# Image block: normalised 3x3 convolution, Fourier mixing, FP8 feed-forward layer

A Trainium2 kernel in Tile, and a series of changes to it. Each change is traced through the code, then its result is given.

For each image the kernel runs a normalised 3x3 convolution (as a transform over four-row tiles), a two-stage Fourier mixing with per-channel complex weights, and a feed-forward layer in FP8. `plan` puts every step of every image into one list, `order`, with a position of `8 * b + when` plus shifts from `SHIFT`, and `run` emits the steps in sorted order, so that several images overlap. TensorE multiplies into PSUM tags "a", "q", "c" and "b"; ScalarE and VectorE evacuate and combine; DMA queues move tokens and the two DRAM intermediates `da` and `de`. Rotating tiles come from pools with a slot count per tag, while `img`, `xas`, `ys`, `ss` and `hqs` are fixed buffers that are reused. Dependencies between accesses are tracked in emission order and enforced by generated semaphores.

## The inputs

The reference program's inputs, by name, type and shape:

~~~text
x: float32 [32, 56, 56, 96]
L0_conv_ln_w: float32 [96]
L0_conv_ln_b: float32 [96]
L0_conv_w_in: float32 [96, 384]
L0_conv_b_in: float32 [384]
L0_conv_conv_w: float32 [3, 3, 192, 96]
L0_conv_conv_b: float32 [96]
L1_attn_w1: float32 [192, 96]
L1_attn_bn1_gamma: float32 [192]
L1_attn_bn1_beta: float32 [192]
L1_attn_bn1_mean: float32 [192]
L1_attn_bn1_var: float32 [192]
L1_attn_r: float32 [192, 192]
L1_attn_i: float32 [192, 192]
L1_attn_rb: float32 [192]
L1_attn_ib: float32 [192]
L1_attn_w2: float32 [96, 192]
L1_attn_bn2_gamma: float32 [96]
L1_attn_bn2_beta: float32 [96]
L1_attn_bn2_mean: float32 [96]
L1_attn_bn2_var: float32 [96]
L1_ffn_W1: float32 [384, 96]
L1_ffn_b1: float32 [384]
L1_ffn_W2: float32 [96, 384]
L1_ffn_b2: float32 [96]
~~~

## The kernel

This version passes the check below.

~~~python
from contextlib import ExitStack, contextmanager
import numpy as np
import concourse.bass as bass
import concourse.tile as tile
from concourse import mybir
from concourse.masks import make_identity
from concourse._compat import with_exitstack
from concourse.hw_specs import TRN2Spec
F32 = mybir.dt.float32
F16 = mybir.dt.float16
F8 = mybir.dt.float8e5
AF = mybir.ActivationFunctionType
ALU = mybir.AluOpType
AX = mybir.AxisListType
C = 96
HW = 56
N = HW * HW
N2, NT1 = 28, 112
HP = 64
BANK = 512
NQ = HP + HW
NP = 28
PG = 4
NS = NP // PG
UNITS = ((0, 8), (8, 16), (16, 24), (24, 28))
H = 192
FF = 384
WG, WC = HW // 4, 6
PAIRS = ((1, 3), (2, 4), (0, 5))
G4 = 4
NG = N2 // G4
EPS = 1e-5
LN_CHUNKS = ((0, 8), (8, 16), (16, 24), (24, 28))
NT, CT = 4, N2 // 4
CB, NR = 32, 3
ROWS4 = (2, 3, 0, 1)
SLOT = {i: k for k, i in enumerate(ROWS4)}
HALVES = ((0, 4), (4, NG))
ORDER = [CT * t + g for g in range(NG) for t in range(NT)]
LN_W, LN_B, B_IN, BN1, BN2, NPAR = 0, 1, 2, 4, 12, 16
RD, IDG, RB, IB = range(4)
SHIFT = {
    "back": 0.016, "back_end": -0.049, "conv_end": 0.319, "conv_end:2:1": 0.035, "conv_first": 0.24,
    "conv_first:0": -0.152, "conv_last": 0.284, "conv_part": 0.25, "conv_part:1:0": -1.292, "conv_part:2:1": 0.03,
    "conv_tokens": 0.24, "conv_tokens:0:1": -0.118, "conv_tokens:1": -0.08, "deviation": 0.071,
    "deviation:1": -0.023, "fetch": 0.364, "fetch_a": 0.059, "fetch_a:3": 0.296, "fetch_a:4": 0.619,
    "fetch_a:5": 0.174, "fetch_y": 0.167, "fetch_y:6": 1.932, "ffn_end": -0.036, "ffn_end:5": 0.211,
    "ffn_first": -0.312, "ffn_first:0:1": 0.338, "ffn_first:1": 0.027, "ffn_first:2": 0.021,
    "ffn_first:2:1": -0.304, "ffn_first:3:2": -0.175, "ffn_middle": -0.085, "ffn_middle:1:1": -0.102,
    "ffn_middle:2": 0.023, "ffn_middle:5": -0.011, "ffn_middle:6": -0.156, "ffn_middle:6:2": 0.223,
    "ffn_second": -0.087, "ffn_second:2": 0.003, "ffn_start": -0.085, "forth": 0.014, "forth:0": 0.016,
    "forth:5:0": 0.224, "forth:5:1": -0.073, "forth_a": 0.013, "load": 0.179, "make_image": 0.24,
    "make_image:0:4": 0.012, "norm_b": 0.24, "normal": 0.071, "normal:1:0": -0.209, "normal:2:2": 0.065,
    "normal:6:0": -0.106, "second": 0.046, "second_back": 0.046, "second_back:0:0": -0.061, "second_back:1": -0.034,
    "second_back:2:2": 0.039, "second_parts:0:0": -0.03, "second_parts:1:0": -0.059, "second_parts:1:2": 0.22,
    "second_parts:2:1": 0.016, "second_parts:2:2": 0.11, "second_relus": -0.027, "second_relus:0:0": 0.092,
    "second_relus:0:1": -0.147, "second_relus:1:1": 0.116, "second_relus:1:2": 0.038, "second_relus:2:0": 0.003,
    "second_w2": 0.046, "second_w2:2": 0.01, "store": -0.085, "store:3": 0.36, "store:4": 0.04, "store:6": -0.25,
    "store_a": 0.016, "store_a:2": 0.657, "store_back": 0.077, "store_back:1:2": -0.126, "store_back:2": 0.123,
    "take_in": 0.376, "tokens_a": 0.014,
}
def shifts(name, args):
    return [name] + [f"{name}:{':'.join(map(str, args[: n + 1]))}" for n in range(len(args))]
def width(p):
    return HW + (p < UNITS[0][1])
def first(p):
    return 2 * (HW * p + min(p, UNITS[0][1]))
@with_exitstack
def hybrid_kernel(ctx: ExitStack, tc: tile.TileContext, x, par, spar, cpar, w_in, conv_w, w1, w2, fw1, fb1, fw2, fb2, fa, fb, ib, ia, rows, ones6, out):
    nc = tc.nc
    nb = x.shape[0]
    const = ctx.enter_context(tc.tile_pool(name="const", bufs=1))
    ident = const.tile([128, 128], F32, name="ident")
    make_identity(nc, ident)
    ident8 = const.tile([NQ, 2, HW], F8, name="ident8")
    nc.vector.tensor_copy(ident8, ident[:NQ].rearrange("p (h q) -> p h q", h=2)[:, :, :HW], saturate=False)
    mhalf = const.tile([NQ, N2], F32, name="mhalf")
    nc.gpsimd.memset(mhalf, -0.5)
    fa_sb = const.tile([NQ, HP], F32, name="fa_sb")
    ia_sb = const.tile([NQ + 1, HP], F32, name="ia_sb")
    fb_sb = const.tile([112, first(NP)], F32, name="fb_sb")
    ib_sb = const.tile([114, NP, 112], F32, name="ib_sb")
    par_sb = const.tile([C, NPAR], F32, name="par_sb")
    spar_sb = const.tile([128, 2, 4], F32, name="spar_sb")
    cpar_sb = const.tile([128, NR], F32, name="cpar_sb")
    wv = const.tile([C + 1, WC, 3, C], F32, name="wv")
    w1a = const.tile([C + 1, H], F32, name="w1a")
    w2x = const.tile([128, C], F32, name="w2x")
    w2y = const.tile([128, 2, C], F32, name="w2y")
    w1q = const.tile([C, FF], F8, name="w1q")
    w2q = const.tile([128, 3, C], F8, name="w2q")
    b1q = const.tile([128, 3], F32, name="b1q")
    b2q = const.tile([NQ, G4, C], F16, name="b2q")
    img = const.tile([C + 1, HW + 2, WC, WG], F32, name="img")
    rows_sb = const.tile([NQ, 2 * WC * WG], F32, name="rows_sb")
    xas = [const.tile([NQ, 8, C], F32, name=f"xa{i}") for i in range(2)]
    ys = [const.tile([NQ + 1, 2, 2, 2, C], F32, name=f"y{i}") for i in range(2)]
    ss = [const.tile([128, CT, 2, HP], F32, name=f"s{i}") for i in range(2)]
    hqs = [const.tile([128, 3, G4, 2, HP], F8, name=f"hq{i}") for i in range(2)]
    scal = const.tile([128, 3, 2], F32, name="scal")
    b18 = const.tile([128, 3], F8, name="b18")
    b28 = const.tile([NQ, C], F8, name="b28")
    xnp = ctx.enter_context(tc.tile_pool(name="xnp", bufs=2))
    sums = ctx.enter_context(tc.tile_pool(name="sums", bufs=8))
    stp = ctx.enter_context(tc.tile_pool(name="stp", bufs=3))
    psum = ctx.enter_context(tc.tile_pool(name="psum", bufs=1, space=bass.MemoryType.PSUM))
    psq = ctx.enter_context(tc.tile_pool(name="psq", bufs=2, space=bass.MemoryType.PSUM))
    def sums_of(st, t):
        for j in range(0, t.shape[1], 2):
            nc.vector.bn_stats(
                st[:, j : j + 2].rearrange("p j s -> p (j s)"), t[:, j : j + 2, :C].rearrange("p j c -> p c j")
            )
    def powers(st, kind, name):
        n = st.shape[1]
        var = stp.tile([NQ, n], F32, tag=f"var{kind}", name=f"var_{name}")
        nc.vector.tensor_scalar(var, st[:, :, 2], 1.0 / C, EPS, ALU.mult, ALU.add)
        rs = sums.tile([NQ, n], F32, tag=f"rs{kind}", name=f"rs_{name}")
        nc.gpsimd.tensor_tensor(rs, var, mhalf[:, :n], ALU.pow)
        return var, rs
    def stats(t, kind, b, i):
        name = f"{kind}_{b}_{i}"
        st = stp.tile([NQ, t.shape[1], 3], F32, tag=f"st{kind}", name=f"st_{name}")
        sums_of(st, t)
        return st[:, :, 1], *powers(st, kind, name)
    def to_channels(xs, b, g, kind):
        rows, n = xs.shape[2], NT1 if xs.dtype == F8 else NQ
        ps = psum.tile([rows, G4, n], F32, tag="a", bufs=2, name=f"tp_{kind}_{b}_{g}")
        for j in range(G4):
            if xs.dtype == F8:
                nc.tensor.matmul(ps[:, j, :], xs[:, j, :], ident8.rearrange("p h q -> p (h q)"), start=True, stop=True)
            else:
                nc.tensor.transpose(ps[:, j, :], xs[:, j, :], ident[:NQ, :NQ])
        return ps
    def image(xa, b, g):
        for t0 in (0, 2):
            ps = psq.tile([C, 2, 2, WC * WG], F32, tag="q", name=f"im_{b}_{g}_{t0}")
            for j in range(2):
                nc.tensor.matmul(ps[:, j], xa[:, t0 + j, :], rows_sb, start=True, stop=True)
            j0 = 1 + CT * t0 + g
            at = img[:C, j0]
            part = tuple(at.ap[0])
            to = bass.AP(at.tensor, at.offset, [part, (CT * WC * WG, 2), (N2 * WC * WG, 2), (1, WC * WG)])
            nc.scalar.copy(to, ps)
    def together(products, begin=True):
        for i, (to, lhs, rhs) in enumerate(products):
            if begin and i == 0:
                nc.tensor.matmul(to, lhs, rhs, start=True, stop=True)
                continue
            with tc.high_priority():
                tc.keep_in_program_order(nc.tensor.matmul(to, lhs, rhs, start=True, stop=True))
    def columns(k, at):
        a = img[:, at : at + CT + N2, k, :]
        part = tuple(a.ap[0])
        return bass.AP(a.tensor, a.offset, [part, (WC * WG, CT), (N2 * WC * WG, 2), (1, WG)])
    def conv(s, b, r, part):
        pool, tag = (psum2, "c") if b == 0 and part else (psq, "q")
        ps = s[part] = pool.tile([128, 2, CT, 2, WG], F32, tag=tag, name=f"cv_{b}_{r}_{part}")
        for at, k in enumerate(PAIRS[part]):
            for dx in range(3):
                for t in range(NT):
                    cols = columns(k, CT * t + dx)
                    w = wv[:, k, dx, r * CB : (r + 1) * CB]
                    args = ps[t * CB : (t + 1) * CB, at], w, cols
                    if at + dx + t == 0:
                        nc.tensor.matmul(*args, start=True, stop=False)
                        continue
                    with tc.high_priority():
                        tc.keep_in_program_order(nc.tensor.matmul(*args, start=(dx == 0), stop=(dx == 2)))
        if part == 0:
            m = s["m"] = work.tile([128, 2, CT, 2, WG], F32, tag="m", name=f"m_{b}_{r}")
            nc.scalar.copy(m, s.pop(0))
    def conv_sums(s, b, r):
        m, ps = s.pop("m"), s.pop(1)
        sd = s["sd"] = work.tile([128, 2, 2, CT, 2, WG], F32, tag="sd", name=f"sd_{b}_{r}")
        nc.vector.tensor_tensor(sd[:, 0], m, ps, ALU.add)
        nc.vector.tensor_tensor(sd[:, 1], m, ps, ALU.subtract)
        s["y"] = ss[(b * NR + r) % 2]
        conv_row(s, 1, 1, 2.0)
        conv_row(s, 2, 0, 4.0)
    def conv_row(s, row, at, scale):
        y = s["y"][:, :, :, SLOT[row] * WG : (SLOT[row] + 1) * WG]
        nc.vector.scalar_tensor_tensor(y, s["sd"][:, at, 1], scale, s["sd"][:, at, 0], ALU.mult, ALU.add)
    def conv_silu(s, r):
        sd = s["sd"]
        nc.vector.tensor_tensor(sd[:, :, 0], s.pop(2), sd[:, :, 0], ALU.add)
        conv_row(s, 0, 0, 1.0)
        conv_row(s, 3, 1, 8.0)
        y = s["y"][:, :, :, :HW]
        nc.scalar.activation(y, y, AF.Silu, bias=cpar_sb[:, r : r + 1])
    def to_tokens(s, b, r, half):
        g0, g1 = HALVES[half]
        pool, tag, bufs = (psq, "q", None) if b else (psum, "a", 2)
        pt = pool.tile([NQ, g1 - g0, 128], F32, tag=tag, bufs=bufs, name=f"st_{b}_{r}_{half}")
        for g in range(g0, g1):
            nc.tensor.transpose(pt[:, g - g0, :], s[:, g].rearrange("c h q -> c (h q)")[:, :NQ], ident)
        return pt
    def channels(xs, b, g):
        ps = to_channels(xs, b, g, "n2")
        n2t = w3.tile([C + 1, G4, NQ], F32, tag="n2t", bufs=2, name=f"n2t_{b}_{g}")
        nc.scalar.copy(n2t, ps)
        return n2t
    def product_a(n2t, rs, h, b, g, j2):
        ph = psum2.tile([NQ, 2, H], F32, tag="c", name=f"ph_{b}_{g}_{j2}")
        for j in range(2):
            nc.tensor.matmul(ph[:, j, :], n2t[:, 2 * j2 + j, :], w1a, start=True, stop=True)
        for j in (2 * j2, 2 * j2 + 1):
            nc.scalar.activation(h[:, j], ph[:, j % 2], AF.Relu, scale=rs[:, j : j + 1])
    def transform_a(h, u, b, g):
        pa = psum2.tile([128, 2, BANK], F32, tag="b", bufs=1, name=f"pa_{b}_{g}")[:, :, : 2 * H]
        together(
            [
                (pa[HP * c : HP * (c + 1), r], fa_sb[HP * r : HP * r + HW], h[HP * r : HP * r + HW, 2 * c : 2 * c + 2])
                for c in (1, 0)
                for r in (1, 0)
            ]
        )
        nc.scalar.copy(u.rearrange("m r j c -> m r (j c)"), pa)
    def forward(ats, b, m, u):
        p0, p1 = UNITS[m]
        w = width(p0)
        n = PG if u < 2 else (p1 - p0) // 2
        px = psum2.tile([128, n, 2, w], F32, tag="c", name=f"px_{b}_{m}_{u}")
        for j in range(n):
            for half in range(1 if u < 2 else 2):
                p = p0 + u * PG + j if u < 2 else p0 + half * n + j
                rows = slice(0, 128) if u < 2 else slice(64 * half, 64 * half + 64)
                lhs = ats[p // PG][:, p % PG, :128] if u < 2 else ats[p // PG][:, p % PG, 128:]
                nc.tensor.matmul(px[rows, j], lhs, fb_sb[:, first(p) : first(p + 1)], start=True, stop=True)
        i = int(u == 2)
        idg, ibi = spar_sb[:, i, IDG : IDG + 1], spar_sb[:, i, IB : IB + 1]
        re, im = px[:, :, 0, :], px[:, :, 1, :]
        av = work.tile([128, 3, n, w], F32, tag="av", name=f"av_{b}_{m}_{u}")
        nc.scalar.activation(av[:, 0], im, AF.Abs, scale=idg)
        nc.scalar.activation(av[:, 2], re, AF.Identity, scale=idg, bias=ibi)
        nc.scalar.activation(av[:, 1], re, AF.Relu, scale=scal[:, 0, i : i + 1], bias=scal[:, 1, i : i + 1])
        return px, av
    def parts(px, av, b, m, u):
        i = int(u == 2)
        rd, mrd = spar_sb[:, i, RD : RD + 1], scal[:, 2, i : i + 1]
        re, im = px[:, :, 0, :], px[:, :, 1, :]
        sv = work.tile(list(av.shape), F32, tag="sv", name=f"sv_{b}_{m}_{u}")
        nc.vector.scalar_tensor_tensor(sv[:, 0], re, rd, av[:, 0], ALU.mult, ALU.add)
        nc.vector.scalar_tensor_tensor(sv[:, 1], im, mrd, av[:, 2], ALU.mult, ALU.add)
        nc.scalar.activation(sv[:, 1], sv[:, 1], AF.Relu)
        nc.vector.scalar_tensor_tensor(sv[:, 2], im, rd, av[:, 2], ALU.mult, ALU.add)
        return sv
    def relus(sv, av, gt, u):
        i, n = int(u == 2), av.shape[2]
        rb = spar_sb[:, i, RB : RB + 1]
        nc.vector.scalar_tensor_tensor(gt[:, u, :n, 0, :], sv[:, 0], rb, av[:, 1], ALU.add, ALU.max)
        nc.vector.scalar_tensor_tensor(gt[:, u, :n, 1, :], sv[:, 2], 0.0, sv[:, 1], ALU.max, ALU.subtract)
    def four(m, j0):
        p0, p1 = UNITS[m]
        return [[p0 + half * (p1 - p0) // 2 + j0 + j for j in range(2)] for half in range(2)]
    def product_w2(gt, b, m, j0):
        k = 2 * width(UNITS[m][0])
        pg = psum2.tile([k, 2, 2, C], F32, tag="c", name=f"pg_{b}_{m}_{j0}")
        for j in range(2):
            lhs = gt[:, 2, j0 + j].rearrange("c r k -> c (r k)")
            nc.tensor.matmul(pg[:, :, j, :], lhs, w2y, start=True, stop=False, skip_group_check=True)
            for half in range(2):
                p = four(m, j0)[half][j] - UNITS[m][0]
                lhs = gt[:, p // PG, p % PG].rearrange("c r k -> c (r k)")
                nc.tensor.matmul(pg[:, half, j, :], lhs, w2x, start=False, stop=True, skip_group_check=True)
        gw = work.tile([k, 2, 2, C], F32, tag="gw", name=f"gw_{b}_{m}_{j0}")
        nc.scalar.copy(gw.rearrange("k h j c -> k (h j c)"), pg.rearrange("k h j c -> k (h j c)"))
        return gw
    def inverse(gw, b, m, j0):
        pe = psum2.tile([112, 2, 2, C], F32, tag="c", name=f"pe_{b}_{m}_{j0}")
        for half, ps in enumerate(four(m, j0)):
            for j, p in enumerate(ps):
                nc.tensor.matmul(pe[:, half, j, :], ib_sb[: gw.shape[0], p, :], gw[:, half, j, :], start=True, stop=True)
        es = work.tile([112, 2, 2, C], F32, tag="es", name=f"es_{b}_{m}_{j0}")
        nc.scalar.copy(es.rearrange("k h j c -> k (h j c)"), pe.rearrange("k h j c -> k (h j c)"))
        return es
    def transform_out(y, b, q):
        n = min(2, NG - 2 * q)
        ps = psum2.tile([128, 2, G4, BANK // G4], F32, tag="b", bufs=1, name=f"py_{b}_{q}")[:, :n, :, :C]
        products = []
        for h in range(2):
            for r in reversed(range(n)):
                rows = slice(HP * r, HP * r + HW + 1)
                to = ps[HP * h : HP * (h + 1), r].rearrange("p (i j) c -> p i j c", i=2)
                products.append((to, ia_sb[rows], y[rows, :, h]))
        together(products)
        return ps.rearrange("p r j c -> p (r j) c")
    def ffn_tokens(xs, b, g):
        ps = to_channels(xs, b, g, "n3")
        n3t = work.tile([C, G4 * NT1], F8, tag="n3t", name=f"n3t_{b}_{g}")
        nc.scalar.copy(n3t, ps.rearrange("c j p -> c (j p)"), saturate=False)
        return n3t
    def ffn_in(n3t, b, g, k):
        pf = psum.tile([128, G4 * NT1], F32, tag="a", bufs=2, name=f"pf_{b}_{g}_{k}")
        nc.tensor.matmul(pf, w1q[:, k * 128 : (k + 1) * 128], n3t, start=True, stop=True)
        h1 = w3.tile([128, G4 * NT1], F16, tag="h1", name=f"h1_{b}_{g}_{k}")
        nc.scalar.copy(h1, pf)
        return h1
    def ffn_relu(h1, h2, k):
        nc.vector.tensor_scalar(h2[:, k], h1, b1q[:, k : k + 1], 0.0, ALU.add, ALU.max)
    def ffn_round(h2, b, g):
        hq = hqs[(b * NG + g) % len(hqs)]
        nc.vector.tensor_copy(
            hq.rearrange("k i j h q -> k (i j h) q")[:, :, :HW], h2.rearrange("k i (t q) -> k (i t) q", q=HW), saturate=False
        )
        return hq
    def ffn_out(hq, b, g):
        po = psum2.tile([128, G4, C], F32, tag="c", name=f"po_{b}_{g}")
        for j in range(G4):
            for k in range(3):
                at = hq[:, k, j].rearrange("k h q -> k (h q)")
                nc.tensor.matmul(po[:, j, :], at, w2q[:, k, :], start=(k == 0), stop=(k == 2))
        y1 = work.tile([NQ, G4, C], F16, tag="y1", name=f"y1_{b}_{g}")
        nc.scalar.copy(y1, po[:NQ])
        return y1
    def ffn_add(y1, tg, b, g):
        nc.vector.tensor_tensor(y1, y1, b2q, ALU.add)
        nc.vector.tensor_tensor(tg, tg, y1, ALU.add)
    def in_turn(to, what, early=True):
        load = nc.sync.dma_start(to, what)
        if early:
            tc.keep_in_program_order(load)
    class Image:
        def __init__(self, b):
            self.b = b
            self.tokens = x[b]
            self.result = out[b]
            self.t, self.s, self.n2t, self.h2, self.hq = {}, {}, {}, {}, {}
            self.u, self.at, self.gt, self.gw, self.held = {}, {}, {}, {}, {}
            self.xq, self.xa, self.rs, self.xl, self.y, self.norm = {}, {}, {}, {}, {}, {}
            self.shift = {}
        def hold(self, half):
            n = G4 * (HALVES[half][1] - HALVES[half][0])
            self.t[half] = tpool.tile([NQ, n, C + 1], F32, tag=f"t{half}", name=f"t_{self.b}_{half}")
        def load(self, i):
            if i % 2 == 0:
                self.hold(i // 2)
            j0, j1 = LN_CHUNKS[i]
            in_turn(self.chunk(i)[:, :, :C], self.tokens[:, j0:j1, :], self.b < 3)
        def chunk(self, i):
            j0, j1 = LN_CHUNKS[i]
            return self.t[i // 2][:, i % 2 * 8 : i % 2 * 8 + j1 - j0, :]
        def group(self, g):
            return self.t[g // 4][:, g % 4 * G4 : (g % 4 + 1) * G4, :]
    def fetch(im, i):
        j0, j1 = LN_CHUNKS[i]
        if im.b == 0:
            im.load(i)
            im.xl[i] = im.chunk(i)[:, :, :C]
        else:
            im.xl[i] = xnp.tile([NQ, j1 - j0, C], F32, tag="xl", bufs=3, name=f"xl_{im.b}_{i}")
            in_turn(im.xl[i], im.tokens[:, j0:j1, :], im.b < 3)
    def take_in(im, i):
        xl = im.xl.pop(i)
        n = xl.shape[1]
        _, _, rs = stats(xl, "a", im.b, i)
        im.xa[i] = xas[(im.b * len(LN_CHUNKS) + i) % len(xas)]
        nc.vector.tensor_tensor(im.xa[i][:, :n], xl, rs.unsqueeze(2).to_broadcast([NQ, n, C]), ALU.mult)
    def make_image(im, i, j):
        image(im.xa[i][:, j : j + NT], im.b, (LN_CHUNKS[i][0] + j) // NT)
    def conv_part(im, r, part):
        if part == 0:
            im.s[r] = {}
        conv(im.s[r], im.b, r, part)
    def conv_first(im, r):
        conv_sums(im.s[r], im.b, r)
    def conv_last(im, r):
        conv_silu(im.s[r], r)
    def conv_tokens(im, r, half):
        im.held["st", r, half] = to_tokens(im.s[r]["y"], im.b, r, half)
    def conv_end(im, r, half):
        t = im.t[half][:, :, r * CB : (r + 1) * CB]
        st = im.held.pop(("st", r, half)).rearrange("p j (t c) -> p (j t) c", c=CB)
        nc.vector.tensor_tensor(t, st, t, ALU.add)
    def norm_b(im, i):
        im.rs[i] = stats(im.chunk(i), "b", im.b, i)
    def deviation(im, i):
        _, var, rs = im.rs[i]
        nc.vector.tensor_tensor(im.chunk(i)[:, :, C], var, rs, ALU.mult)
    def tokens_a(im, g):
        im.n2t[g] = channels(im.group(g), im.b, g)
    def forth(im, g, j2):
        rs = im.rs[g // 2][2][:, g % 2 * G4 : (g % 2 + 1) * G4]
        if j2 == 0:
            im.held["h", g] = work.tile([NQ, G4, H], F32, tag="h", name=f"h_{im.b}_{g}")
        product_a(im.n2t[g], rs, im.held["h", g], im.b, g, j2)
    def forth_a(im, g):
        if g == 0:
            im.da = dram.tile([HW, HW, H], F32, tag="da", name=f"da_{im.b}")
        im.u[g] = work.tile([128, 2, 2, H], F32, tag="u", name=f"u_{im.b}_{g}")
        transform_a(im.held.pop(("h", g)), im.u[g], im.b, g)
    def store_a(im, g):
        u = im.u.pop(g).rearrange("m r j c -> m (r j) c")
        for c in range(2):
            to = im.da[(2 * g + c) * G4 : (2 * g + c + 1) * G4].rearrange("n m c -> m n c")
            nc.sync.dma_start(to, u[HP * c : HP * c + HW])
    def fetch_a(im, g):
        if g < NS:
            im.at[g] = w3.tile([112, PG, H], F32, tag="at", name=f"at_{im.b}_{g}")
            rows = im.da.rearrange("n (k p) c -> (n k) p c", p=NP)
            nc.sync.dma_start(im.at[g], rows[:, g * PG : (g + 1) * PG, :])
    def second(im, m, u):
        im.held["px", m, u] = forward(im.at, im.b, m, u)
        if u == 2:
            for g in range(UNITS[m][0] // PG, UNITS[m][1] // PG):
                im.at.pop(g)
    def second_parts(im, m, u):
        px, av = im.held.pop(("px", m, u))
        im.held["sv", m, u] = parts(px, av, im.b, m, u), av
    def second_relus(im, m, u):
        if u == 0:
            w = width(UNITS[m][0])
            im.gt[m] = work.tile([128, 3, PG, 2, w], F32, tag="gt", name=f"gt_{im.b}_{m}")
        relus(*im.held.pop(("sv", m, u)), im.gt[m], u)
    def second_w2(im, m, j0):
        im.gw[m, j0] = product_w2(im.gt[m], im.b, m, j0)
    def second_back(im, m, j0):
        if m + j0 == 0:
            im.de = dram.tile([NP, 112, C], F32, tag="de", name=f"de_{im.b}")
        im.held["es", m, j0] = inverse(im.gw.pop((m, j0)), im.b, m, j0)
    def store_back(im, m, j0):
        p0, p1 = UNITS[m]
        es = im.held.pop(("es", m, j0))
        rows = im.de[p0:p1].rearrange("(h j) m c -> m h j c", h=2)
        for half in range(2):
            nc.sync.dma_start(rows[:, half, j0 : j0 + 2], es[:, half])
    def fetch_y(im, g):
        if g < NG:
            q, r = divmod(g, 2)
            if r == 0:
                im.y[q] = ys[(im.b * ((NG + 1) // 2) + q) % len(ys)]
            rows = im.de.rearrange("p (k n) c -> (p k) n c", n=HW)
            to = im.y[q][HP * r : HP * r + HW].rearrange("p i h j c -> p (i h j) c")
            nc.sync.dma_start(to, rows[:, 2 * g * G4 : 2 * (g + 1) * G4, :])
    def back(im, q):
        im.held["py", q] = transform_out(im.y.pop(q), im.b, q)
    def back_end(im, q):
        t = im.chunk(q)[:, :, :C]
        nc.vector.tensor_tensor(t, im.held.pop(("py", q))[:NQ], t, ALU.add)
        mu, _, rs = stats(im.chunk(q), "c", im.b, q)
        im.norm[q] = mu, None, rs
    def normal(im, g, j):
        i = g // 2
        mu, _, rs = im.norm[i]
        if j == 0:
            im.xq[g] = xnp.tile([NQ, G4, C], F8, tag="xn", bufs=2, name=f"xn_{im.b}_{g}")
            if g % 2 == 0:
                im.shift[i] = stp.tile([NQ, mu.shape[1]], F32, tag="shift", name=f"shift_{im.b}_{i}")
                nc.vector.scalar_tensor_tensor(im.shift[i], mu, -1.0, rs, ALU.mult, ALU.mult)
        xc = im.xq[g]
        for j in (j, j + 1):
            at = g % 2 * G4 + j
            t, scale = im.chunk(i)[:, at, :C], rs[:, at : at + 1]
            if j < 2:
                nc.scalar.activation(
                    xc[:, j], t, AF.Identity, bias=im.shift[i][:, at : at + 1], scale=scale, saturate=False
                )
            else:
                nc.vector.tensor_scalar(
                    xc[:, j], t, mu[:, at : at + 1], scale, ALU.subtract, ALU.mult, saturate=False
                )
    def ffn_start(im, g):
        im.held["n3", g] = ffn_tokens(im.xq.pop(g), im.b, g)
    def ffn_first(im, g, k):
        im.held["h1", g, k] = ffn_in(im.held["n3", g], im.b, g, k)
    def ffn_middle(im, g, k):
        if k == 0:
            im.h2[g] = work.tile([128, 3, G4 * NT1], F16, tag="h2", name=f"h2_{im.b}_{g}")
        ffn_relu(im.held.pop(("h1", g, k)), im.h2[g], k)
        if k == 2:
            im.hq[g] = ffn_round(im.h2.pop(g), im.b, g)
    def ffn_second(im, g):
        im.held["y1", g] = ffn_out(im.hq.pop(g), im.b, g)
    def ffn_end(im, g):
        ffn_add(im.held.pop(("y1", g)), im.group(g)[:, :, :C], im.b, g)
    def store(im, g):
        nc.sync.dma_start(im.result[:, g * G4 : (g + 1) * G4, :], im.group(g)[:, :, :C])
    order = []
    def plan(b):
        im = Image(b)
        def put(when, f, *args):
            when += sum(SHIFT.get(key, 0) for key in shifts(f.__name__, args))
            order.append((8 * b + when, len(order), lambda: f(im, *args)))
        last = b == nb - 1
        CONV, FIRST, BACK, FFN = ALL
        S0, SS = 0, 2
        if nb - 4 < b < nb - 1:
            BACK, FFN = BACK + 0.4, FFN + 0.284
        if last:
            CONV, FIRST, FFN = CONV - 0.074, FIRST - 0.016, FFN - 0.721
            S0, SS = -0.831, 2.033
        back_step, ffn_step = (0.82, 0.962) if last else (0.775, 0.971)
        for i, (j0, j1) in enumerate(LN_CHUNKS):
            at = CONV - 2.485 + 0.531 * i
            ahead = 12 if b == 0 else 2.489 - 0.157 * i
            put(CONV - 7.98 + 0.01 * i if b == 1 else at - ahead, fetch, i)
            put(at - 0.551, take_in, i)
            for j in range(0, j1 - j0, NT):
                put(at + 0.08 * j + 0.08, make_image, i, j)
            put(CONV + (5.967 if b else 5.7) + 1.132 * i, norm_b, i)
            put(FIRST + 2 * i - (0.477 if b else 0.6), deviation, i)
            if b:
                put(CONV - 0.346 + 0.78 * i, load, i)
        for r in range(NR if b else 0):
            at = CONV + 1.91 * r
            for part, when in enumerate((0, 0.139, 1.039)):
                put(at + when, conv_part, r, part)
            put(at + 0.72, conv_first, r)
            put(at + 1.252, conv_last, r)
            for half in range(2):
                put(at + 1.757 + 0.21 * half, conv_tokens, r, half)
                put(at + 1.858 + 0.21 * half, conv_end, r, half)
        if b == 0:
            at = CONV
            for r in range(NR + 1):
                steps = []
                if r < NR:
                    steps += [(conv_part, r, 0), (conv_part, r, 1), (conv_part, r, 2), (conv_first, r)]
                if r:
                    steps += [(conv_tokens, r - 1, 0), (conv_end, r - 1, 0)]
                    steps += [(conv_tokens, r - 1, 1), (conv_end, r - 1, 1)]
                if r < NR:
                    steps += [(conv_last, r)]
                for f, *args in steps:
                    put(at, f, *args)
                    at += 0.214
        for g in range(NG):
            at = FIRST + g
            put(at - 0.407, tokens_a, g)
            for j2 in range(2):
                put(at + 0.065 + 0.371 * j2, forth, g, j2)
            put(at + 0.9, forth_a, g)
            put(at + 1.2, store_a, g)
            at = BACK + back_step * g
            put(max(S0 + 3 * SS + 2 - 0.003, at - 2.5), fetch_y, g)
            if g % 2 == 0:
                put(at + 0.3, back, g // 2)
                put(at + (0.9 if g < NG - 1 else 0.4), back_end, g // 2)
            at = FFN + ffn_step * g
            put(at - 0.797, normal, g, 0)
            put(at - 0.639, normal, g, 2)
            put(at - 0.329, ffn_start, g)
            for k in range(3):
                put(at + 0.336 * k, ffn_first, g, k)
                put(at + 0.336 * k + 0.17, ffn_middle, g, k)
            put(at + 0.96, ffn_second, g)
            put(at + 0.986, ffn_end, g)
            put(at + 1.497, store, g)
        for g in range(NS):
            put(max(FIRST + 7.433, S0 + g - (1.479 if g % 2 else 1.674)), fetch_a, g)
        for m, (p0, p1) in enumerate(UNITS):
            both = p1 - p0 > PG
            for at, u in ((0, 0), (0.606, 1), (1.099, 2)) if both else ((0.088, 0), (0.674, 2)):
                at += S0 + SS * m + (0.125 if m + u == 0 else 0)
                put(at, second, m, u)
                put(at + 0.22, second_parts, m, u)
                put(at + 0.47, second_relus, m, u)
            for j0 in range(0, (p1 - p0) // 2, 2):
                at = S0 + SS * m + (2.024 if both else 1.221) + 0.062 * j0
                put(at, second_w2, m, j0)
                put(at + 0.2, second_back, m, j0)
                put(at + 0.575, store_back, m, j0)
    def load(im, i):
        im.load(i)
    CONV, FIRST, BACK, FFN = -15.042, -8.232, 8.036, 10.805
    ALL = CONV, FIRST, BACK, FFN
    for b in range(nb):
        plan(b)
    order.sort(key=lambda step: step[:2])
    def run(until):
        while order and order[0][0] < until:
            order.pop(0)[2]()
    nc.scalar.dma_start(rows_sb, rows)
    nc.scalar.dma_start(img[C : C + 1], ones6)
    for s in ss:
        nc.gpsimd.memset(s[:, :, :, HW:], 0.0)
    for hq in hqs:
        nc.gpsimd.memset(hq.rearrange("k i j h q -> k (i j h) q")[:, :, HW:], 0.0)
    nc.gpsimd.memset(img[:C, 0], 0.0)
    nc.gpsimd.memset(img[:C, HW + 1], 0.0)
    dram = ctx.enter_context(tc.tile_pool(name="dram", bufs=2, space=bass.MemoryType.DRAM))
    tpool = ctx.enter_context(tc.tile_pool(name="tpool", bufs=4))
    with tc.tile_pool(name="setup", bufs=1) as sp, tc.tile_pool(
        name="setup_ps", bufs=2, space=bass.MemoryType.PSUM
    ) as spp:
        cw = sp.tile([C, 2, 9, C], F32, name="cw")
        for g in range(2):
            nc.scalar.dma_start(cw[:, g], conv_w.rearrange("k (g d) o -> g d k o", g=2)[g])
        order.pop(0)[2]()
        nc.sync.dma_start(par_sb, par)
        win = sp.tile([C, H], F32, name="win")
        nc.sync.dma_start(win, w_in)
        run(CONV - 5)
        centre = const.tile([C, C], F32, name="centre")
        nc.vector.tensor_scalar(centre, ident[:C, :C], -1.0 / C, None, ALU.add)
        diag = sp.tile([C, C + 1], F32, name="diag")
        nc.vector.tensor_scalar(diag[:, :C], centre, par_sb[:, LN_W : LN_W + 1], None, ALU.mult)
        nc.vector.tensor_copy(diag[:, C : C + 1], par_sb[:, LN_B : LN_B + 1])
        wt = sp.tile([C, 2, C + 1], F32, name="wt")
        for g in range(2):
            ps = spp.tile([128, 512], F32, tag="ps", name=f"ps_wt{g}")
            nc.tensor.matmul(ps[:C, : C + 1], win[:, g * C : (g + 1) * C], diag, start=True, stop=True)
            nc.vector.tensor_copy(wt[:, g, :], ps[:C, : C + 1])
            nc.vector.tensor_tensor(
                wt[:, g, C : C + 1], wt[:, g, C : C + 1], par_sb[:, B_IN + g : B_IN + g + 1], ALU.add
            )
        weff = sp.tile([C + 1, 9, C], F32, name="weff")
        for y in range(3):
            ps = spp.tile([128, 512], F32, tag="ps", name=f"ps_we{y}")
            for k in range(3):
                for g in range(2):
                    nc.tensor.matmul(
                        ps[: C + 1, k * C : (k + 1) * C], wt[:, g, :], cw[:, g, 3 * y + k, :], start=(g == 0), stop=(g == 1)
                    )
            nc.scalar.copy(weff[:, 3 * y : 3 * y + 3, :], ps[: C + 1, : 3 * C].rearrange("c (k o) -> c k o", k=3))
        r0, r1, r2 = (weff[:, 3 * y : 3 * y + 3, :] for y in range(3))
        even = [sp.tile([C + 1, 3, C], F32, name=f"even{i}") for i in range(2)]
        for e, (k, s0, s1) in zip(even, ((1, -1.0 / 6, -1.0 / 6), (3, 1.0 / 24, 1.0 / 12))):
            nc.vector.tensor_scalar(e, r0, s0, None, ALU.mult)
            nc.vector.scalar_tensor_tensor(e, r2, s0 if k == 1 else 4 * s0, e, ALU.mult, ALU.add)
        for e, (k, s1) in zip(even, ((1, -1.0 / 6), (3, 1.0 / 12))):
            nc.vector.scalar_tensor_tensor(wv[:, k], r1, s1, e, ALU.mult, ALU.add)
        for e, (k, s1) in zip(even, ((1, -1.0 / 6), (3, 1.0 / 12))):
            nc.vector.scalar_tensor_tensor(wv[:, k + 1], r1, -s1, e, ALU.mult, ALU.add)
        nc.scalar.mul(wv[:, 0], r0, 0.25)
        nc.scalar.copy(wv[:, 5], r2)
        run(CONV)
    work = ctx.enter_context(tc.tile_pool(name="work", bufs=2))
    w3 = ctx.enter_context(tc.tile_pool(name="w3", bufs=3))
    psum2 = ctx.enter_context(tc.tile_pool(name="psum2", bufs=2, space=bass.MemoryType.PSUM))
    spare = {}
    def passing(name, rows, n):
        if not spare:
            spare["t"], spare["at"] = work.tile([128, 3 * PG * 2 * width(0)], F32, tag="gt", name="spare"), 0
        at = spare["at"]
        spare["at"] += n
        return spare["t"][:rows, at : at + n]
    def bn_fold(name, at, n):
        scale, bias = passing(f"s{name}", C, n), passing(f"o{name}", C, n)
        p = par_sb[:, at : at + 4 * n]
        tc.keep_in_program_order(nc.vector.tensor_scalar(scale, p[:, 3 * n : 4 * n], EPS, None, ALU.add))
        nc.gpsimd.tensor_tensor(scale, scale, mhalf[:C, :n], ALU.pow)
        tc.keep_in_program_order(nc.vector.tensor_tensor(scale, scale, p[:, 0:n], ALU.mult))
        tc.keep_in_program_order(nc.vector.tensor_tensor(bias, p[:, 2 * n : 3 * n], scale, ALU.mult))
        tc.keep_in_program_order(nc.vector.tensor_tensor(bias, p[:, n : 2 * n], bias, ALU.subtract))
        return scale, bias
    def bank(name):
        return psum2.tile([128, 384], F32, tag="c", name=f"ps_{name}")
    raw = {}
    def ask_weights():
        raw["w1"] = passing("w1", C, 2 * (C + 1)).rearrange("h (g c) -> h g c", g=2)
        nc.sync.dma_start(raw["w1"][:, :, :C], w1.rearrange("(g h) c -> h g c", g=2))
        nc.sync.dma_start(cpar_sb, cpar)
        nc.sync.dma_start(spar_sb, spar)
        nc.sync.dma_start(fa_sb, fa)
        raw["w2"] = passing("w2", C, 256)
        nc.sync.dma_start(raw["w2"][:, :H], w2)
    def ask_tables():
        in_turn(fb_sb, fb)
    def ask_rest():
        raw["f1"] = passing("f1", 128, 3 * C).rearrange("h (k c) -> h k c", k=3)
        in_turn(raw["f1"], fw1.rearrange("(k h) c -> h k c", k=3))
        raw["f2"] = passing("f2", C, FF)
        in_turn(raw["f2"], fw2)
        raw["b1"], raw["b2"] = passing("b1", 128, 3), passing("b2", NQ, C)
        in_turn(raw["b1"], fb1)
        in_turn(raw["b2"], fb2.partition_broadcast(NQ).squeeze(1))
        in_turn(ia_sb, ia)
        in_turn(ib_sb, ib)
    def make_w1():
        w1s = raw["w1"]
        scale, bias = bn_fold("1", BN1, 2)
        ps = bank("w1")
        for g in range(2):
            tc.keep_in_program_order(nc.vector.tensor_scalar(w1s[:, g, :C], w1s[:, g, :C], scale[:, g : g + 1], None, ALU.mult))
            tc.keep_in_program_order(nc.vector.tensor_copy(w1s[:, g, C : C + 1], bias[:, g : g + 1]))
            nc.tensor.transpose(ps[: C + 1, g * C : (g + 1) * C], w1s[:, g, :], ident[:C, :C])
        tc.keep_in_program_order(nc.vector.tensor_copy(w1a, ps[: C + 1, :H]))
        ps = bank("w1c")
        nc.tensor.matmul(ps[:C, :H], centre, w1a[:C], start=True, stop=True)
        tc.keep_in_program_order(nc.vector.tensor_copy(w1a[:C], ps[:C, :H]))
    def make_w2():
        w2s = raw["w2"]
        scale, bias = bn_fold("2", BN2, 1)
        tc.keep_in_program_order(nc.vector.tensor_scalar(w2s[:, :H], w2s[:, :H], scale, None, ALU.mult))
        tc.keep_in_program_order(nc.vector.tensor_copy(w2s[:, H:], w2s[:, 128:H]))
        nc.gpsimd.memset(w2y, 0.0)
        ps = bank("w2")
        for g in range(2):
            nc.tensor.transpose(ps[:, g * C : (g + 1) * C], w2s[:, g * 128 : (g + 1) * 128], ident[:C, :C])
        tc.keep_in_program_order(nc.vector.tensor_copy(w2x, ps[:, :C]))
        for i in range(2):
            tc.keep_in_program_order(nc.vector.tensor_copy(w2y[64 * i : 64 * i + 64, i, :], ps[64 * i : 64 * i + 64, C : 2 * C]))
        ps = bank("o2")
        nc.tensor.transpose(ps[:1, :C], bias, ident[:C, :C])
        row = passing("row", 1, C)
        tc.keep_in_program_order(nc.vector.tensor_copy(row, ps[:1, :C]))
        for y in ys:
            for r in range(2):
                at = y[HP * r + HW : HP * r + HW + 1].rearrange("p i h j c -> p (i h j) c")
                nc.sync.dma_start(at, row.unsqueeze(1).to_broadcast([1, 2 * G4, C]))
        tc.keep_in_program_order(nc.vector.tensor_scalar(scal[:, 0, :], spar_sb[:, :, RD], 2.0, None, ALU.mult))
        tc.keep_in_program_order(nc.vector.tensor_scalar(scal[:, 1, :], spar_sb[:, :, RB], 2.0, None, ALU.mult))
        tc.keep_in_program_order(nc.vector.tensor_scalar(scal[:, 2, :], spar_sb[:, :, RD], -1.0, None, ALU.mult))
    def make_ffn():
        ps = bank("f1")
        for k in range(3):
            nc.tensor.transpose(ps[:C, k * 128 : (k + 1) * 128], raw["f1"][:, k, :], ident)
        nc.vector.tensor_copy(w1q, ps[:C, :FF], saturate=False)
        ps = bank("f2")
        for k in range(3):
            nc.tensor.transpose(ps[:, k * C : (k + 1) * C], raw["f2"][:, k * 128 : (k + 1) * 128], ident[:C, :C])
        nc.vector.tensor_copy(w2q.rearrange("h k c -> h (k c)"), ps[:, : 3 * C], saturate=False)
        nc.vector.tensor_copy(b18, raw["b1"], saturate=False)
        nc.vector.tensor_copy(b1q, b18)
        nc.vector.tensor_copy(b28, raw["b2"], saturate=False)
        for i in range(G4):
            nc.vector.tensor_copy(b2q[:, i, :], b28)
    for when, f in (
        (CONV + 0.01, ask_weights),
        (CONV + 0.05, make_w1),
        (CONV + 4.3, make_w2),
        (CONV + 6, ask_tables),
        (CONV + 9, ask_rest),
        (-2.5, make_ffn),
    ):
        order.append((when, len(order), f))
    order.sort(key=lambda step: step[:2])
    run(8 * nb + 24)
PLACES = [4 * g + i for i in ROWS4 for g in range(WG)]
COLUMNS = [N2 * h + CT * (2 * c + j) + g for g in range(NG) for c in range(2) for h in range(2) for j in range(2)]
def OUT_SHAPE(nb):
    return nb, NQ, N2, C
def in_places(x):
    nb = x.shape[0]
    y = np.zeros((nb, 2, HP, N2, C), np.float32)
    y[:, :, :HW] = x.reshape(nb, HW, 2, N2, C)[:, PLACES][:, :, :, ORDER].transpose(0, 2, 1, 3, 4)
    return y.reshape(nb, 2 * HP, N2, C)[:, :NQ]
def dft_tables():
    n1, p = np.arange(HW), np.arange(NP)
    th = 2 * np.pi * np.outer(n1, p) / HW
    w = np.stack([np.cos(th), -np.sin(th)], 1)
    w[:, 1, 0] = np.cos(np.pi * n1)
    w = w.reshape(HW, HW)[PLACES]
    fa, ia = np.zeros((NQ, HP)), np.zeros((NQ + 1, HP))
    for r in (0, HP):
        fa[r : r + HW, :HW] = w
        ia[r : r + HW, :HW] = w.reshape(HW, 2, NP).transpose(2, 1, 0).reshape(HW, HW)
        ia[r + HW, :HW] = 1
    n2 = np.array(COLUMNS)
    fb = np.zeros((HW, 2, first(NP)))
    ib = np.zeros((114, NP, 2, HW))
    for p in range(NP):
        f, v = np.zeros((HW, 2, 2, width(p))), np.zeros((2, width(p), 2, HW))
        for at in range(HW + (p == 0)):
            lone, k2 = divmod(at, N2 + 1) if p == 0 else (None, at)
            k = (p if lone is None else N2 * lone) + HW * k2
            ph = 2 * np.pi * (k * n2 % N) / N
            co, si = np.cos(ph) / HW, np.sin(ph) / HW
            if k == 0 or 2 * k == N:
                si = np.zeros(HW)
            once = 0.5 if k == 0 or 2 * k == N else 1.0
            if lone is None:
                f[:, 0, 0, at], f[:, 1, 0, at] = co, si
                f[:, 0, 1, at], f[:, 1, 1, at] = -si, co
                v[0, at, 0], v[1, at, 0] = co, -si
                v[0, at, 1], v[1, at, 1] = si, co
            else:
                f[:, lone, 0, at], f[:, lone, 1, at] = co, -si
                v[0, at, lone], v[1, at, lone] = once * co, -si
        fb[..., first(p) : first(p + 1)] = f.reshape(HW, 2, -1)
        ib[: 2 * width(p), p] = v.reshape(-1, 2, HW)
    sums = np.array(
        [
            [4, 0, -5, 0, 1, 0],
            [0, -4, -4, 1, 1, 0],
            [0, 4, -4, -1, 1, 0],
            [0, -2, -1, 2, 1, 0],
            [0, 2, -1, -2, 1, 0],
            [0, 4, 0, -5, 0, 1],
        ]
    )
    rows = np.zeros((HW, WC, WG))
    ones6 = np.zeros((HW + 2, WC, WG))
    for g in range(WG):
        for i in range(6):
            if 0 <= 4 * g + i - 1 < HW:
                rows[4 * g + i - 1, :, g] = sums[:, i]
                ones6[1 : HW + 1, :, g] += sums[:, i]
    rows2 = np.zeros((NQ, 2, WC * WG))
    for h in range(2):
        rows2[HP * h : HP * h + HW, h] = rows[PLACES].reshape(HW, -1)
    tables = fa, fb.reshape(112, -1), ib.reshape(114, NP, 112), ia, rows2.reshape(NQ, -1), ones6[None]
    return [np.ascontiguousarray(a, np.float32) for a in tables]
WINDOW = (1, 1, 4)
@contextmanager
def short_window():
    E, depth = mybir.EngineType, TRN2Spec.ENG_ISSUE_QUEUE_DEPTH
    TRN2Spec.ENG_ISSUE_QUEUE_DEPTH = depth | dict(zip((E.Activation, E.DVE, E.PE), WINDOW))
    try:
        yield
    finally:
        TRN2Spec.ENG_ISSUE_QUEUE_DEPTH = depth
def kernel(**inputs):
    import concourse.bacc as bacc
    from concourse.bass_utils import run_bass_kernel_spmd
    a = {k: np.asarray(v) for k, v in inputs.items()}
    nb = a["x"].shape[0]
    def halves(v):
        return v.reshape(2, C).T
    par = [a["L0_conv_ln_w"], a["L0_conv_ln_b"], halves(a["L0_conv_b_in"][:H])]
    par += [halves(a[f"L1_attn_bn1_{k}"]) for k in ("gamma", "beta", "mean", "var")]
    par += [a[f"L1_attn_bn2_{k}"] for k in ("gamma", "beta", "mean", "var")]
    spar = [np.diagonal(a["L1_attn_r"]), np.diagonal(a["L1_attn_i"]), a["L1_attn_rb"], a["L1_attn_ib"]]
    spar = [np.stack([v[:128], np.tile(v[128:], 2)], 1) for v in spar]
    fa, fb, ib, ia, rows, ones6 = dft_tables()
    arrays = {
        "x": in_places(a["x"]),
        "par": np.concatenate([v.reshape(C, -1) for v in par], 1),
        "spar": np.stack(spar, 2),
        "cpar": np.tile(a["L0_conv_conv_b"].reshape(NR, 1, CB), (1, NT, 1)).reshape(NR, 128).T,
        "w_in": a["L0_conv_w_in"][:, :H],
        "conv_w": a["L0_conv_conv_w"].reshape(9, H, C),
        "w1": a["L1_attn_w1"],
        "w2": a["L1_attn_w2"],
        "fw1": a["L1_ffn_W1"],
        "fb1": a["L1_ffn_b1"].reshape(3, 128).T,
        "fw2": a["L1_ffn_W2"],
        "fb2": a["L1_ffn_b2"].reshape(1, C),
        "fa": fa,
        "fb": fb,
        "ib": ib,
        "ia": ia,
        "rows": rows,
        "ones6": ones6,
    }
    nc = bacc.Bacc("TRN2", target_bir_lowering=False, num_devices=1, dynamic_dma_scratch_size=1024)
    feed, args = {}, []
    for name, v in arrays.items():
        v = np.ascontiguousarray(v)
        feed[f"in_{name}"] = v
        args.append(nc.dram_tensor(f"in_{name}", v.shape, mybir.dt.from_np(v.dtype), kind="ExternalInput").ap())
    args.append(nc.dram_tensor("out_0", (nb, NQ, N2, C), F32, kind="ExternalOutput").ap())
    with short_window(), tile.TileContext(nc, schedule_with_timeline_sim=True) as tc:
        hybrid_kernel(tc, *args)
    r = run_bass_kernel_spmd(nc, [feed], core_ids=[0])
    out = r.results[0]["out_0"]
    out = np.stack([out[:, :HW], out[:, HP:]], 1)[:, :, np.argsort(PLACES)][:, :, :, np.argsort(ORDER)]
    return out.transpose(0, 2, 1, 3, 4).reshape(nb, HW, HW, C)
~~~

## The check

Each version is built for the chip and then run in the instruction-level simulator with its race detector on. The run must end, and the outputs must be finite and agree with the reference within bounds. A version can fail by a data race (a PSUM bank conflict among them), a semaphore race, a deadlock, NaN or inf, wrong values, a read of memory that it has not written, or a refusal by the build. The simulator fills memory that was never written with NaN and refuses most reads of bytes that still belong to an earlier tile. Tile gives a tile its slot at its first write; tiles of one tag take their slots in the order in which the code first writes them, while other ready work may be reordered; a deadlock over slots is found when the kernel is built.

## Change 1, to the kernel above

This one passes the check and is taken as given; a later change starts from it.

~~~diff
--- before.py
+++ after.py
@@ -40,24 +40,36 @@
 LN_W, LN_B, B_IN, BN1, BN2, NPAR = 0, 1, 2, 4, 12, 16
 RD, IDG, RB, IB = range(4)
 SHIFT = {
-    "back": 0.016, "back_end": -0.049, "conv_end": 0.319, "conv_end:2:1": 0.035, "conv_first": 0.24,
-    "conv_first:0": -0.152, "conv_last": 0.284, "conv_part": 0.25, "conv_part:1:0": -1.292, "conv_part:2:1": 0.03,
-    "conv_tokens": 0.24, "conv_tokens:0:1": -0.118, "conv_tokens:1": -0.08, "deviation": 0.071,
-    "deviation:1": -0.023, "fetch": 0.364, "fetch_a": 0.059, "fetch_a:3": 0.296, "fetch_a:4": 0.619,
-    "fetch_a:5": 0.174, "fetch_y": 0.167, "fetch_y:6": 1.932, "ffn_end": -0.036, "ffn_end:5": 0.211,
-    "ffn_first": -0.312, "ffn_first:0:1": 0.338, "ffn_first:1": 0.027, "ffn_first:2": 0.021,
-    "ffn_first:2:1": -0.304, "ffn_first:3:2": -0.175, "ffn_middle": -0.085, "ffn_middle:1:1": -0.102,
-    "ffn_middle:2": 0.023, "ffn_middle:5": -0.011, "ffn_middle:6": -0.156, "ffn_middle:6:2": 0.223,
-    "ffn_second": -0.087, "ffn_second:2": 0.003, "ffn_start": -0.085, "forth": 0.014, "forth:0": 0.016,
-    "forth:5:0": 0.224, "forth:5:1": -0.073, "forth_a": 0.013, "load": 0.179, "make_image": 0.24,
-    "make_image:0:4": 0.012, "norm_b": 0.24, "normal": 0.071, "normal:1:0": -0.209, "normal:2:2": 0.065,
-    "normal:6:0": -0.106, "second": 0.046, "second_back": 0.046, "second_back:0:0": -0.061, "second_back:1": -0.034,
-    "second_back:2:2": 0.039, "second_parts:0:0": -0.03, "second_parts:1:0": -0.059, "second_parts:1:2": 0.22,
-    "second_parts:2:1": 0.016, "second_parts:2:2": 0.11, "second_relus": -0.027, "second_relus:0:0": 0.092,
-    "second_relus:0:1": -0.147, "second_relus:1:1": 0.116, "second_relus:1:2": 0.038, "second_relus:2:0": 0.003,
-    "second_w2": 0.046, "second_w2:2": 0.01, "store": -0.085, "store:3": 0.36, "store:4": 0.04, "store:6": -0.25,
-    "store_a": 0.016, "store_a:2": 0.657, "store_back": 0.077, "store_back:1:2": -0.126, "store_back:2": 0.123,
-    "take_in": 0.376, "tokens_a": 0.014,
+    "back": 0.027, "back_end": -0.049, "back_end:2": -0.057, "conv_end": 0.41, "conv_end:0:1": 0.519,
+    "conv_first": 0.025, "conv_first:0": 0.17, "conv_first:2": -0.009, "conv_last": 0.264, "conv_last:2": -0.042,
+    "conv_part": 0.279, "conv_part:1:0": -1.292, "conv_part:1:1": 0.088, "conv_part:2:1": 0.03,
+    "conv_tokens": 0.269, "conv_tokens:0:1": -0.118, "conv_tokens:1": -0.08, "conv_tokens:1:0": 0.004,
+    "conv_tokens:2:1": -0.249, "deviation": -0.063, "deviation:1": -0.023, "fetch": 0.436, "fetch:3": 0.682,
+    "fetch_a": 0.033, "fetch_a:3": 0.249, "fetch_a:4": 0.619, "fetch_a:5": 0.174, "fetch_a:6": -0.088,
+    "fetch_y": 0.125, "fetch_y:4": 0.481, "ffn_end": -0.001, "ffn_end:2": 0.033, "ffn_end:3": 0.262,
+    "ffn_end:5": 0.211, "ffn_first": -0.312, "ffn_first:0:1": 0.338, "ffn_first:1": 0.027, "ffn_first:2": 0.021,
+    "ffn_first:2:1": -0.304, "ffn_first:3:2": -0.175, "ffn_first:4:0": 0.003, "ffn_first:4:1": -0.033,
+    "ffn_first:5:1": -0.014, "ffn_first:6:2": 0.067, "ffn_middle": -0.085, "ffn_middle:0:0": 0.081,
+    "ffn_middle:1:1": -0.102, "ffn_middle:2": 0.023, "ffn_middle:2:1": 0.181, "ffn_middle:3:2": -0.003,
+    "ffn_middle:4": -0.145, "ffn_middle:4:0": -0.007, "ffn_middle:5": -0.011, "ffn_middle:6": -0.156,
+    "ffn_middle:6:2": 0.127, "ffn_second": -0.085, "ffn_second:2": 0.064, "ffn_start": -0.085,
+    "ffn_start:0": -0.068, "ffn_start:2": 0.001, "forth": 0.043, "forth:0": 0.016, "forth:2:1": 0.029,
+    "forth:5:0": 0.224, "forth:5:1": -0.073, "forth:6:0": 0.02, "forth_a": 0.042, "forth_a:0": 0.017,
+    "forth_a:3": -0.063, "load": -0.208, "load:2": 0.605, "make_image": 0.171, "make_image:0": 0.002,
+    "make_image:0:4": 0.012, "make_image:1:4": -0.429, "make_image:2": 0.06, "make_image:2:4": 0.003,
+    "norm_b": 0.233, "norm_b:0": -0.002, "norm_b:1": 0.517, "norm_b:2": 0.512, "normal": 0.011, "normal:0:0": 0.097,
+    "normal:1:0": -0.209, "normal:2": 0.035, "normal:2:2": 0.065, "normal:3:0": -0.071, "normal:4:0": -0.167,
+    "normal:5:0": -1.006, "normal:5:2": 0.034, "normal:6": -0.106, "normal:6:0": -0.122, "second": 0.075,
+    "second:2:1": 0.003, "second_back": 0.101, "second_back:0:0": -0.061, "second_back:0:2": 0.036,
+    "second_back:1": -0.034, "second_parts": 0.018, "second_parts:0:1": -0.092, "second_parts:1:0": -0.059,
+    "second_parts:1:2": 0.22, "second_parts:2:2": 0.11, "second_parts:3:2": -0.073, "second_relus:0:0": 0.092,
+    "second_relus:0:1": -0.147, "second_relus:0:2": -0.142, "second_relus:1:0": 0.197, "second_relus:1:1": 0.159,
+    "second_relus:2": 0.163, "second_relus:2:0": 0.058, "second_relus:2:1": 0.051, "second_relus:3:0": 0.049,
+    "second_w2": 0.075, "second_w2:0:0": -0.023, "second_w2:2": 0.01, "store": -0.222, "store:3": 0.041,
+    "store:4": 0.04, "store:6": -0.25, "store_a": -0.165, "store_a:2": 0.657, "store_a:3": 0.064,
+    "store_back": 0.106, "store_back:0": 0.038, "store_back:1:2": -0.126, "store_back:2": 0.123,
+    "store_back:2:0": -0.125, "store_back:2:2": 0.567, "take_in": 0.236, "take_in:0": -0.009, "tokens_a": 0.075,
+    "tokens_a:3": -0.08,
 }
 def shifts(name, args):
     return [name] + [f"{name}:{':'.join(map(str, args[: n + 1]))}" for n in range(len(args))]
~~~

## Change 2, on top of change 1

~~~diff
--- before.py
+++ after.py
@@ -434,7 +434,7 @@
         es = im.held.pop(("es", m, j0))
         rows = im.de[p0:p1].rearrange("(h j) m c -> m h j c", h=2)
         for half in range(2):
-            nc.sync.dma_start(rows[:, half, j0 : j0 + 2], es[:, half])
+            nc.scalar.dma_start(rows[:, half, j0 : j0 + 2], es[:, half])
     def fetch_y(im, g):
         if g < NG:
             q, r = divmod(g, 2)
~~~

The change issues the two DMAs of `store_back`, which write `es` to `im.de`, from the scalar queue in place of the sync queue. Two things are to be checked: whether `fetch_y` on the sync queue reads `im.de` only after both halves have landed, and whether each DMA waits for the `nc.scalar.copy` that fills `es` and is done before that slot is rewritten.

Seven `store_back` steps per image issue 14 DMAs that together write all 28 rows of `im.de`. Each `fetch_y` takes 8 columns from each 56-column half of every one of those rows, so it depends on all 14. The latest `store_back`, `m` 3, is emitted at 7.902 and the earliest `fetch_y` at 8.122; in the last image they are at 7.170 and 7.390. The Trainium skill, "DMA: Bandwidth & Descriptors", states that sharing a queue does not order two DMAs and that only the full semaphore count shows landed data. The tracked read-after-write wait therefore does the ordering, on either queue.

The copy into `es` for (0, 0) is emitted at 2.264 and its DMAs at 2.743; they are tracked readers, so the scalar sequencer waits for the copy to complete. Tag "es" has two slots, released after all accessors. The closest reuse is (3, 0), copied at 7.522 over (2, 0), whose DMAs are emitted at 6.703. The slot of (2, 2), stored at 7.519, is rewritten at 10.264, or 9.433 when the next image is the last. Each rewrite waits on DMAs emitted ahead of it.

Verdict: it passes the check.

Result: the version passed the check.

## Change 3, to the kernel above

~~~diff
--- before.py
+++ after.py
@@ -254,7 +254,7 @@
         return [[p0 + half * (p1 - p0) // 2 + j0 + j for j in range(2)] for half in range(2)]
     def product_w2(gt, b, m, j0):
         k = 2 * width(UNITS[m][0])
-        pg = psum2.tile([k, 2, 2, C], F32, tag="c", name=f"pg_{b}_{m}_{j0}")
+        pg = psum2.tile([k, 2, 2, C], F32, tag="b", name=f"pg_{b}_{m}_{j0}")
         for j in range(2):
             lhs = gt[:, 2, j0 + j].rearrange("c r k -> c (r k)")
             nc.tensor.matmul(pg[:, :, j, :], lhs, w2y, start=True, stop=False, skip_group_check=True)
@@ -266,7 +266,7 @@
         nc.scalar.copy(gw.rearrange("k h j c -> k (h j c)"), pg.rearrange("k h j c -> k (h j c)"))
         return gw
     def inverse(gw, b, m, j0):
-        pe = psum2.tile([112, 2, 2, C], F32, tag="c", name=f"pe_{b}_{m}_{j0}")
+        pe = psum2.tile([112, 2, 2, C], F32, tag="b", name=f"pe_{b}_{m}_{j0}")
         for half, ps in enumerate(four(m, j0)):
             for j, p in enumerate(ps):
                 nc.tensor.matmul(pe[:, half, j, :], ib_sb[: gw.shape[0], p, :], gw[:, half, j, :], start=True, stop=True)
~~~

The change moves the PSUM tiles `pg` of `product_w2` and `pe` of `inverse` from tag "c" to tag "b" of `psum2`, without a `bufs` argument. Two things are to be checked: whether the slots that tag "b" receives fit PSUM's eight banks beside the other tags, and whether `pa`, `py`, `pg` and `pe` can each obtain a slot without a circular wait.

Tags "a", "q" and "c" have two one-bank slots each, six banks. `pa`, [128, 2, 512] F32, and `py`, [128, 2, 4, 128] F32, are each 4096 bytes or two banks, and both ask for `bufs=1`, which fills the eight. `pg` and `pe` hold 384 F32, but share slots sized to the tag's largest tile. Having no `bufs`, they take `bufs=2` from `psum2`. Tag "b" is thus asked for one slot and for two, and a tag in a pool has a single count. Two slots of two banks would also make ten banks in all.

For image 0, `forth_a` of group 0 stands at -8.232 + 0.9 + 0.013 = -7.319, so `pa_0_0` sets the count to one. `second_w2` (0, 0) follows at 2.024 + 0.046 = 2.070, and `product_w2` requests `pg` with two. The build stops at that call. `pe` carries the same conflict but belongs to `second_back` at 2.209. No circular wait can be reached, because slots are scheduled only on leaving the context.

Verdict: the build refuses it.

Result: the version was refused by the build.

~~~text
AssertionError: In a pool, same tags must have the same bufs, align_bytes and offset, but bufs 2 != 1 or align_bytes 32 != 32 or offset None != None for b
  line 571, in run: order.pop(0)[2]()
  line 482, in <lambda>: order.append((8 * b + when, len(order), lambda: f(im, *args)))
  line 415, in second_w2: im.gw[m, j0] = product_w2(im.gt[m], im.b, m, j0)
  line 257, in product_w2: pg = psum2.tile([k, 2, 2, C], F32, tag="b", name=f"pg_{b}_{m}_{j0}")
~~~

## Change 4, on top of change 2

~~~diff
--- before.py
+++ after.py
@@ -266,7 +266,7 @@
         return [[p0 + half * (p1 - p0) // 2 + j0 + j for j in range(2)] for half in range(2)]
     def product_w2(gt, b, m, j0):
         k = 2 * width(UNITS[m][0])
-        pg = psum2.tile([k, 2, 2, C], F32, tag="c", name=f"pg_{b}_{m}_{j0}")
+        pg = psum2.tile([k, 2, 2, C], F32, tag="b", name=f"pg_{b}_{m}_{j0}")
         for j in range(2):
             lhs = gt[:, 2, j0 + j].rearrange("c r k -> c (r k)")
             nc.tensor.matmul(pg[:, :, j, :], lhs, w2y, start=True, stop=False, skip_group_check=True)
@@ -278,7 +278,7 @@
         nc.scalar.copy(gw.rearrange("k h j c -> k (h j c)"), pg.rearrange("k h j c -> k (h j c)"))
         return gw
     def inverse(gw, b, m, j0):
-        pe = psum2.tile([112, 2, 2, C], F32, tag="c", name=f"pe_{b}_{m}_{j0}")
+        pe = psum2.tile([112, 2, 2, C], F32, tag="b", name=f"pe_{b}_{m}_{j0}")
         for half, ps in enumerate(four(m, j0)):
             for j, p in enumerate(ps):
                 nc.tensor.matmul(pe[:, half, j, :], ib_sb[: gw.shape[0], p, :], gw[:, half, j, :], start=True, stop=True)
~~~

The change allocates `pg` and `pe` under tag "b" of `psum2`, which `transform_a` and `transform_out` use with `bufs=1`, in place of tag "c". Two things are to be checked: whether a `py` tile held until `back_end` is released without needing work queued behind a waiting `pg` or `pe`, and whether tag "b" at its resulting slot count fits PSUM with tags "a", "q" and "c".

`back` creates `py` of q 0 at 8.363 and `back_end` reads it at 8.887. That add needs only `py` and `t`, and neither is computed from a `pg` or `pe` requested after that `py`, so the data form no circle. The first `pg` is requested at 2.024 + 0.075 - 0.023 = 2.076, before any `py` exists, and this place does not decide.

`transform_a` and `transform_out` request tag "b" with `bufs=1` for tiles of 4096 bytes, two banks. With two banks each for "a", "q" and "c" that makes eight. `pg` and `pe` name the same tag without `bufs` and so inherit `bufs=2` from `psum2`; two slots of two banks would bring the total to ten.

The conflict of counts is met sooner than any placement. `forth_a` of group 0 in image 0, at -7.273, has fixed tag "b" at one slot through `pa`. At 2.076 `product_w2` asks for `pg` under that tag with two, and tiles of one tag must agree. The build ends there; `pe`, with the same fault, would come at 2.264.

Verdict: the build refuses it.

Result: the version was refused by the build.

~~~text
AssertionError: In a pool, same tags must have the same bufs, align_bytes and offset, but bufs 2 != 1 or align_bytes 32 != 32 or offset None != None for b
  line 583, in run: order.pop(0)[2]()
  line 494, in <lambda>: order.append((8 * b + when, len(order), lambda: f(im, *args)))
  line 427, in second_w2: im.gw[m, j0] = product_w2(im.gt[m], im.b, m, j0)
  line 269, in product_w2: pg = psum2.tile([k, 2, 2, C], F32, tag="b", name=f"pg_{b}_{m}_{j0}")
~~~

## Change 5, to the kernel above

~~~diff
--- before.py
+++ after.py
@@ -313,8 +313,9 @@
         nc.scalar.copy(y1, po[:NQ])
         return y1
     def ffn_add(y1, tg, b, g):
-        nc.vector.tensor_tensor(y1, y1, b2q, ALU.add)
-        nc.vector.tensor_tensor(tg, tg, y1, ALU.add)
+        y2 = work.tile([NQ, G4, C], F16, tag="y2", name=f"y2_{b}_{g}")
+        nc.vector.tensor_tensor(y2, y1, b2q, ALU.add)
+        nc.vector.tensor_tensor(tg, tg, y2, ALU.add)
     def in_turn(to, what, early=True):
         load = nc.sync.dma_start(to, what)
         if early:
@@ -341,6 +342,8 @@
             return self.t[i // 2][:, i % 2 * 8 : i % 2 * 8 + j1 - j0, :]
         def group(self, g):
             return self.t[g // 4][:, g % 4 * G4 : (g % 4 + 1) * G4, :]
+    def ended(g):
+        return [g // 2] if g % 2 or g == NG - 1 else []
     def fetch(im, i):
         j0, j1 = LN_CHUNKS[i]
         if im.b == 0:
~~~

The change makes `ffn_add` write its first sum to a new F16 tile `y2` from `work` rather than over `y1`, and adds a helper `ended` that nothing calls. Two things are to be checked: whether both slots of tag "y2" fit in SBUF beside all other tiles, and whether each `y2` slot is reused only after the second add has read it.

`y2` is [120, 4, 96] in F16, 768 bytes per partition, so its two slots in `work` add 1,536 bytes. The printed fixed tiles take about 78 KiB, `tpool` 42.5, `xnp`, `sums` and `stp` about 12, `work` about 56 and `w3` about 15, in all about 204 KiB; the `setup` pool has closed before `work` opens. The addition brings this to under 206 KiB. The Trainium skill, "SBUF — State Buffer", gives about 208 KiB usable after a 16 KiB scratch, and the kernel reserves only `dynamic_dma_scratch_size=1024`. The slots fit.

The first add writes `y2` from `y1` and `b2q`; the second reads it into `tg`. Both are emitted inside one `ffn_add`, and `ffn_end` steps run in group order. A slot returns two groups later, after all accessors of its old tile, including that second add. Between the two adds on VectorE the tracked read-after-write wait applies. `y2` is F16 as `y1` was, so the sum rounds alike, and `y1` is released after the first add.

Verdict: it passes the check.

Result: the version passed the check.

## Change 6, to the kernel above

~~~diff
--- before.py
+++ after.py
@@ -644,7 +644,7 @@
         tc.keep_in_program_order(nc.vector.tensor_tensor(bias, p[:, n : 2 * n], bias, ALU.subtract))
         return scale, bias
     def bank(name):
-        return psum2.tile([128, 384], F32, tag="c", name=f"ps_{name}")
+        return psum2.tile([128, 384], F32, tag="b", name=f"ps_{name}")
     raw = {}
     def ask_weights():
         raw["w1"] = passing("w1", C, 2 * (C + 1)).rearrange("h (g c) -> h g c", g=2)
@@ -791,15 +791,6 @@
         rows2[HP * h : HP * h + HW, h] = rows[PLACES].reshape(HW, -1)
     tables = fa, fb.reshape(112, -1), ib.reshape(114, NP, 112), ia, rows2.reshape(NQ, -1), ones6[None]
     return [np.ascontiguousarray(a, np.float32) for a in tables]
-WINDOW = (1, 1, 4)
-@contextmanager
-def short_window():
-    E, depth = mybir.EngineType, TRN2Spec.ENG_ISSUE_QUEUE_DEPTH
-    TRN2Spec.ENG_ISSUE_QUEUE_DEPTH = depth | dict(zip((E.Activation, E.DVE, E.PE), WINDOW))
-    try:
-        yield
-    finally:
-        TRN2Spec.ENG_ISSUE_QUEUE_DEPTH = depth
 def kernel(**inputs):
     import concourse.bacc as bacc
     from concourse.bass_utils import run_bass_kernel_spmd
@@ -840,7 +831,7 @@
         feed[f"in_{name}"] = v
         args.append(nc.dram_tensor(f"in_{name}", v.shape, mybir.dt.from_np(v.dtype), kind="ExternalInput").ap())
     args.append(nc.dram_tensor("out_0", (nb, NQ, N2, C), F32, kind="ExternalOutput").ap())
-    with short_window(), tile.TileContext(nc, schedule_with_timeline_sim=True) as tc:
+    with tile.TileContext(nc, schedule_with_timeline_sim=True) as tc:
         hybrid_kernel(tc, *args)
     r = run_bass_kernel_spmd(nc, [feed], core_ids=[0])
     out = r.results[0]["out_0"]
~~~

The change places the setup tiles of `bank` under tag "b" of `psum2` and removes `short_window`, so scheduling uses the default `ENG_ISSUE_QUEUE_DEPTH`. Two things are to be checked: whether tag "b", given `bufs=1` by `pa` and `py` and no `bufs` by `bank`, fits PSUM's eight banks, and whether the order scheduled at the default depths lets every slot be released.

`bank` makes a [128, 384] F32 tile, 1,536 bytes or one bank, and gives no `bufs`, so tag "b" takes `bufs=2` from `psum2`. `pa` and `py` have 4096 bytes, two banks, under the same tag with `bufs=1`. Tags "a", "q" and "c" occupy two banks each. Slots take the size of the largest tile, so one slot gives eight banks and two give ten. Neither total is settled, because one tag in one pool must have one count and here two are stated.

The order of the list decides which statement is refused. `make_w1` stands at -15.042 + 0.05 = -14.992 and `make_w2` at -10.742; their four calls of `bank` set tag "b" to two slots. `forth_a` of group 0 in image 0 follows at -8.232 + 0.913 = -7.319, and `transform_a` requests `pa` with `bufs=1`. The build stops at that request.

`ENG_ISSUE_QUEUE_DEPTH` affects scheduling, which happens only on leaving the context. The build stops before any order is scheduled at the default depths, so the removal of `short_window` decides nothing.

Verdict: the build refuses it.

Result: the version was refused by the build.

~~~text
AssertionError: In a pool, same tags must have the same bufs, align_bytes and offset, but bufs 1 != 2 or align_bytes 32 != 32 or offset None != None for b
  line 571, in run: order.pop(0)[2]()
  line 482, in <lambda>: order.append((8 * b + when, len(order), lambda: f(im, *args)))
  line 390, in forth_a: transform_a(im.held.pop(("h", g)), im.u[g], im.b, g)
  line 209, in transform_a: pa = psum2.tile([128, 2, BANK], F32, tag="b", bufs=1, name=f"pa_{b}_{g}")[:, :, : 2 * H]
~~~
